# A change to a kernel

A Trainium2 kernel in Tile. Each change is traced through the code before it is run; then its result is given, and at the end why.

## The inputs

From the reference program:

~~~python
kernel_name = 'mk_sandwich_d1_jaxref_r2_48c96b'
~~~

The reference program's inputs, by name, type and shape:

~~~text
L0_attn_r: float32 [8, 2048, 512]
L0_attn_B_re: float32 [64]
L0_attn_B_im: float32 [64]
L0_attn_C_re: float32 [512, 64]
L0_attn_C_im: float32 [512, 64]
L0_attn_P_re: float32 [64]
L0_attn_P_im: float32 [64]
L0_attn_Q_re: float32 [64]
L0_attn_Q_im: float32 [64]
L0_attn_diag_re: float32 [64]
L0_attn_diag_im: float32 [64]
L0_attn_step: float32 [1]
L0_attn_D: float32 [1]
L0_ffn_wf: float32 [512, 512]
L0_ffn_uf: float32 [512, 512]
L0_ffn_bf: float32 [512]
L0_ffn_wi: float32 [512, 512]
L0_ffn_ui: float32 [512, 512]
L0_ffn_bi: float32 [512]
L0_ffn_wc: float32 [512, 512]
L0_ffn_uc: float32 [512, 512]
L0_ffn_bc: float32 [512]
L0_ffn_wo: float32 [512, 512]
L0_ffn_uo: float32 [512, 512]
L0_ffn_bo: float32 [512]
L0_ffn_in_c: float32 [512]
~~~

## The kernel

This version passes the check below. Parts that the changes do not touch are left out, as marked.

~~~python
import math
from contextlib import ExitStack
import numpy as np
import concourse.bass as bass
import concourse.tile as tile
from concourse import mybir
from concourse._compat import with_exitstack
F16 = mybir.dt.float16
F32 = mybir.dt.float32
I32 = mybir.dt.int32
AF = mybir.ActivationFunctionType
ALU = mybir.AluOpType
AX = mybir.AxisListType
PSUM = bass.MemoryType.PSUM
DRAM = bass.MemoryType.DRAM
P = 128
L = 2048
H = 512
NB = 8
NS = 64
NJ = L // P
G = 32
NG = H // G
GB = G * NB
HS = 16
# ... lines 26 to 30 left out
KT = H // P
JF = 4
QC = 4
BP = 2 * P
NQB = NJ // QC
FA11, FA12, FN22, FS1, FS2, FS3, FS4 = range(7)
FB11, FB22, FB21, FT1, FT3, FT2, FT4 = range(7)
UX, UY, UV, UZ = range(4)
FIRST = (((FA11, FB11, UX), (FS2, FT2, UY)), ((FS1, FT1, UV), (FS3, FT3, UZ)))
THEN = ((FA12, FB21, UX), (FN22, FT4, UZ), (FS4, FB22, UV))
# ... lines 41 to 44 left out
def s4_gated_block(ctx, tc, a, dbg=None):
    nc = tc.nc
    V, S, T, Q = nc.vector, nc.scalar, nc.tensor, nc.gpsimd
    dma = nc.sync.dma_start
    const = ctx.enter_context(tc.tile_pool(name="const", bufs=1))
    dram = ctx.enter_context(tc.tile_pool(name="dram", bufs=1, space=DRAM))
    kpad = dram.tile([2, H // HS, 2 * P, HS], F16, name="kpad")
    y_d = dram.tile([NJ, P, H // HS, NB, HS], F32, name="y_d")
    x1_d = dram.tile([NJ, P, NB, H], F32, name="x1_d")
    z_d = dram.tile([NJ, P, NB, H], F32, name="z_d")
    u_d = dram.tile([NJ, P, H], F32, name="u_d")
    wf_d = dram.tile([7, P, 2, 7, 2, BP], F16, name="wf_d")
    uo_d = dram.tile([KT, P, 2, H], F16, name="uo_d")
    cst = const.tile([P, 2 * P + 3 * NJ + 2], F32, name="cst")
    dma(out=cst, in_=a["consts"])
# ... lines 60 to 69 left out
    dma(out=pcol, in_=a["pcol"])
    def col(i):
        return pcol[:, i : i + 1]
    at16 = kp.tile([P, 2, P], F16, name="at16")
    bm16 = kp.tile([P, 2, P], F16, name="bm16")
    aps = kp.tile([P, LEV + 1, 2, P], F16, name="aps")
    ch16 = kp.tile([P, 2, H], F16, name="ch16")
    unsc = const.tile([P, 1], F32, name="unsc")
    def split(hi, lo, src):
        S.activation(hi, src, AF.Copy)
        V.tensor_tensor(lo, src, hi, ALU.subtract)
    nhalf = const.tile([P, NB], F32, name="nhalf")
    V.memset(nhalf, -0.5)
    mu1 = kp.tile([P, NJ, NB], F32, name="mu1")
    rs1 = kp.tile([P, NJ, NB], F32, name="rs1")
    cb = kctx.enter_context(tc.tile_pool(name="cb", bufs=2))
    ectx, mctx, rctx, pctx = ExitStack(), ExitStack(), ExitStack(), ExitStack()
    ce = ectx.enter_context(tc.tile_pool(name="ce", bufs=1))
    cm = mctx.enter_context(tc.tile_pool(name="cm", bufs=1))
    cr = rctx.enter_context(tc.tile_pool(name="cr", bufs=2))
    xp = pctx.enter_context(tc.tile_pool(name="xs", bufs=2, side="right"))
    pm_ = kctx.enter_context(tc.tile_pool(name="pm", bufs=2, space=PSUM))
    with ExitStack() as sctx:
        sp = sctx.enter_context(tc.tile_pool(name="setup", bufs=1, side="right"))
        ps = sctx.enter_context(tc.tile_pool(name="setup_ps", bufs=2, space=PSUM))
        lamb = sp.tile([P, 2 * NS], F32, name="lamb")
        dma(out=lamb, in_=a["lamb"])
        prow = sp.tile([2, 3, 2, NS], F32, name="prow")
        dma(out=prow, in_=a["prow"])
        sg2 = sp.tile([2, 2], F32, name="sg2")
        dma(out=sg2, in_=a["sg2"])
# ... lines 101 to 103 left out
        craw, cs, kk = ck[:, 0], ck[:, 1], ck[:, 2]
        khz = cb.tile([P, 3, H], F16, name="khz", tag="t0", bufs=3)
        kh, zz = khz[:, 0:2], khz[0 : H // HS, 2]
        nc.scalar.dma_start(out=craw, in_=a["ct"])
        V.memset(zz, 0.0)
        for hl in range(2):
            nc.scalar.dma_start(out=kpad[hl, :, 0:P].rearrange("g (i t) h -> g i (t h)", i=4), in_=zz[:, None, :].to_broadcast([H // HS, 4, H]))
# ... lines 111 to 127 left out
        S.activation(dsq, dim, AF.Square)
        S.activation(dsr, dre, AF.Square)
# ... lines 130 to 143 left out
        for q in range(0, NQ, 4):
            ptr = ps.tile([P, 4, P], F32, name="ptr")
            for i in range(4):
                T.transpose(ptr[:, i, :], dcat[:, q + i].rearrange("p c n -> p (c n)"), ident)
            (S.copy if q % 8 else V.tensor_copy)(dT[:, q : q + 4, :], ptr)
        pk = ps.tile([P, NQ, 4], F32, name="pk", tag="ptr")
# ... lines 150 to 160 left out
        def cmul(out, x, y, n, tag):
            w = x.shape[-1]
            t1 = sp.tile([n, 2, w], F32, name="t1" + tag, tag=f"t1_{n}_{w}")
            t2 = sp.tile([n, 2, w], F32, name="t2" + tag, tag=f"t2_{n}_{w}")
            V.tensor_tensor(t1, x, y, ALU.mult)
            V.tensor_tensor(out[:, 0, :], t1[:, 0, :], t1[:, 1, :], ALU.subtract)
# ... lines 167 to 191 left out
        psum_s = ps.tile([8, 2 * NS], F32, name="psum_s", tag="ptr")
# ... lines 193 to 196 left out
        psw = ps.tile([P, P], F32, name="pt")
        for c in range(2):
            T.matmul(psw[:, 0:4], lhsT=s8[:, c].rearrange("p d n -> p (d n)"), rhs=ident[0:8, 4 * c : 4 * c + 4], start=(c == 0), stop=(c == 1))
        cf = sp.tile([P, 4], F32, name="cf")
        V.tensor_scalar(cf[:, 0:1], col(B1), 1.0 / L, None, ALU.mult)
        V.tensor_scalar(cf[:, 1:2], col(B2), sg, 1.0 / L, ALU.mult, ALU.mult)
        V.tensor_scalar(cf[:, 2:3], col(P1), -1.0 / L, None, ALU.mult)
        V.tensor_scalar(cf[:, 3:4], col(P2), nsg, 1.0 / L, ALU.mult, ALU.mult)
        wprod = sp.tile([P, 4], F32, name="wprod")
        V.tensor_tensor(wprod, psw[:, 0:4], cf, ALU.mult)
# ... lines 207 to 239 left out
        V.scalar_tensor_tensor(av[:, 0, :], dgp[:, 0, :], s1i[:, 0, :], tav[:, 0, :], ALU.mult, ALU.subtract)
# ... lines 241 to 258 left out
        pe = ps.tile([P, P], F32, name="pe")
        T.matmul(pe, lhsT=av.rearrange("p c n -> p (c n)"), rhs=bv.rearrange("p c n -> p (c n)"), start=True, stop=True)
        pt = ps.tile([P, P], F32, name="pt")
        T.matmul(pt, lhsT=bv.rearrange("p c n -> p (c n)"), rhs=av.rearrange("p c n -> p (c n)"), start=True, stop=True)
        V.scalar_tensor_tensor(e, ident, dge[:, 0, :], pe, ALU.mult, ALU.add)
        V.scalar_tensor_tensor(e, jmat, dge[:, 1, :], e, ALU.mult, ALU.add)
        V.scalar_tensor_tensor(etr, ident, dge[:, 0, :], pt, ALU.mult, ALU.add)
        V.scalar_tensor_tensor(etr, jmat, ndge, etr, ALU.mult, ALU.add)
        V.tensor_tensor(atr, etr, ident, ALU.add)
        def keep_a(lv, e):
            af = et("af")
            Q.tensor_tensor(af, e, ident, ALU.add)
            split(aps[:, lv, 0, :], aps[:, lv, 1, :], af)
        def double_v(lv, atr):
            n = 1 << lv
            pv = ps.tile([P, P], F32, name="pe")
# ... lines 275 to 277 left out
        for lv in range(1, LEV + 1):
            pe = ps.tile([P, P], F32, name="pe")
            T.matmul(pe, lhsT=atr, rhs=e, start=True, stop=True)
            pt = ps.tile([P, P], F32, name="pt")
            T.matmul(pt, lhsT=e, rhs=atr, start=True, stop=True)
            e2, etr2, atr2 = et("e"), et("etr"), sq16[:, lv]
            V.tensor_tensor(e2, pe, e, ALU.add)
            V.tensor_tensor(etr2, pt, etr, ALU.add)
# ... lines 286 to 288 left out
            atrs.append(atr)
            keep_a(lv, e)
        split(at16[:, 0, :], at16[:, 1, :], atr)
# ... lines 292 to 299 left out
        pm = ps.tile([P, P], F32, name="pt")
# ... lines 301 to 305 left out
        pm2 = ps.tile([P, P], F32, name="pe")
# ... lines 307 to 316 left out
        pb = ps.tile([P, P], F32, name="pt")
        T.transpose(pb, vs, ident)
        split(bm16[:, 0, :], bm16[:, 1, :], pb)
        V.tensor_scalar(cs, craw, nsg, SC, ALU.mult, ALU.mult)
        split(ch16[:, 0, :], ch16[:, 1, :], cs)
        pkk = ps.tile([P, H], F32, name="ptr")
        T.matmul(pkk, lhsT=vs, rhs=cs, start=True, stop=True)
# ... lines 324 to 327 left out
        split(kh[:, 0, :], kh[:, 1, :], kk)
        for hl in range(2):
            dma(out=kpad[hl, :, P : 2 * P].rearrange("g t h -> t g h"), in_=kh[:, hl, :].rearrange("p (g h) -> p g h", h=HS))
    WORDER = (0, 1, 2, 4, 5, 6, 3)
    wjob = {}
    def weight_pieces(w, i):
        sc = SW if w in (0, 1, 2, 3) else SW / 2
        def halves(dst, src, scale):
            S.activation(dst[0], src, AF.Copy, scale=scale)
            V.scalar_tensor_tensor(dst[1], src, scale, dst[0], ALU.mult, ALU.subtract)
        def load():
            wl = wjob[w, i] = FJ.tile([P, 2, H], F32, name="wl")
            dma(out=wl, in_=a["wt"][w].rearrange("(a k) p m -> p k a m", a=2)[:, i])
        def sums(part):
            wl = wjob[w, i]
            a11, a21, a12 = wl[:, 0, 0:BP], wl[:, 0, BP:], wl[:, 1, 0:BP]
            if part == 0:
                ws = wjob["s", w, i] = FJ.tile([P, 4, BP], F32, name="ws")
                V.tensor_tensor(ws[:, 0], a21, wl[:, 1, BP:], ALU.add)
                V.tensor_tensor(ws[:, 2], a11, a21, ALU.subtract)
            else:
                ws = wjob["s", w, i]
                V.tensor_tensor(ws[:, 1], ws[:, 0], a11, ALU.subtract)
                V.tensor_tensor(ws[:, 3], a12, ws[:, 1], ALU.subtract)
        def plain():
            wl = wjob.pop((w, i))
            wr = FJ.tile([P, 3, 2, BP], F16, name="wr")
            halves((wr[:, 0:2, 0], wr[:, 0:2, 1]), wl[:, :, 0:BP], sc)
            halves((wr[:, 2, 0], wr[:, 2, 1]), wl[:, 1, BP:], -sc)
            dma(out=wf_d[WORDER.index(w), :, i, 0:3], in_=wr)
        def summed():
            ws = wjob.pop(("s", w, i))
            wq = FJ.tile([P, 4, 2, BP], F16, name="wq")
            halves((wq[:, :, 0], wq[:, :, 1]), ws, sc)
            dma(out=wf_d[WORDER.index(w), :, i, 3:7], in_=wq)
        return load, lambda: sums(0), lambda: sums(1), plain, summed
    def out_pieces(i):
        def load():
            wl = wjob[7, i] = FJ.tile([P, 2, H], F32, name="wl")
            dma(out=wl, in_=a["wt"][7, 2 * i : 2 * i + 2].rearrange("k p m -> p k m"))
        def split_():
            wl = wjob.pop((7, i))
            wq = FJ.tile([P, 2, 2, H], F16, name="wq")
            S.activation(wq[:, :, 0], wl, AF.Copy, scale=SW / 2)
            V.scalar_tensor_tensor(wq[:, :, 1], wl, SW / 2, wq[:, :, 0], ALU.mult, ALU.subtract)
            dma(out=uo_d[2 * i : 2 * i + 2].rearrange("k p a m -> p k a m"), in_=wq)
        return load, lambda: None, lambda: None, lambda: None, split_
    def first_piece(gt, m):
        un = FJ.tile([P, H], F32, name="un")
        dma(out=un, in_=a["un"][gt, m])
        V.scalar_tensor_tensor(un, un, 1.0, c0r, ALU.mult, ALU.mult, accum_out=puc[:, gt, m : m + 1])
# ... lines 379 to 382 left out
    def lnstat(src, tag):
        n = len(src)
        st = FE.tile([P, n, 6], F32, name="st" + tag)
        mv = FE.tile([P, n, 2], F32, name="mv" + tag, bufs=2)
        rs = FE.tile([P, n], F32, name="rs" + tag, bufs=2)
        for i, v in enumerate(src):
            V.bn_stats(st[:, i], v)
        for i in range(n):
            V.bn_aggr(mv[:, i], st[:, i])
        V.tensor_scalar(rs, mv[:, :, 1], EPS, None, ALU.add)
        return n, mv, rs, tag
    def lnscale(s_, neg=True):
        n, mv, rs, tag = s_
        Q.tensor_tensor(rs, rs, nhalf[:, 0:n], ALU.pow)
        mu = mv[:, :, 0]
        if neg:
            mu = FE.tile([P, n], F32, name="nm" + tag, bufs=2)
            Q.tensor_tensor(mu, mv[:, :, 0], rs, ALU.mult)
            Q.tensor_scalar(mu, mu, -1.0, None, ALU.mult)
        return [(mu[:, i : i + 1], rs[:, i : i + 1]) for i in range(n)]
    xfs = {}
    def forms(q, t, i, xa, pt):
# ... lines 405 to 413 stand in the diff
            S.activation(b1[:, h], pt[h][:, 0:2], AF.Copy)
# ... lines 415 to 422 stand in the diff
        ya = early["y"] = [cb.tile([P, 2, H // HS, 2, HS], F32, name="ya", tag="m", bufs=4) for _ in range(2)]
        xa = cb.tile([P, 2, 2, H], F32, name="xra", tag="t0", bufs=3)
        xb = FJ.tile([P, 2, H], F32, name="xr", tag="wl"), FE.tile([P, 2, H], F32, name="xrb", tag="y")
        for cj in range(QC):
            early[cj] = ya[cj % 2][:, cj // 2], xb[cj // 2] if cj % 2 else xa[:, cj // 2]
        for cj in (0, 2, 1, 3):
            dma(out=early[cj][1], in_=a["r"][0:2, cj * P : (cj + 1) * P].rearrange("t p h -> p t h"))
            dma(out=early[cj][0][:, 0:SE], in_=y_d[cj, :, 0:SE, 0:2])
    def early_y(sl, y):
        v = y.rearrange("p (c b) h -> p c b h", b=NB)
        for i in range(2):
            Q.tensor_copy(early["y"][i][:, :, sl], v[:, i:QC:2, 0:2])
    def early_row(t, parts=(0, 1)):
        st = early.setdefault(("st", t), {})
        def stat(cj):
            y = early[cj][0]
            if t:
                st[cj] = lnstat([y[:, :, t]], "y")
            else:
                sa = st.pop((cj, "a"))
                mv = FE.tile([P, 1, 2], F32, name="mvy", bufs=2)
                rs = FE.tile([P, 1], F32, name="rsy", bufs=2)
# ... lines 445 to 449 left out
        def sum_(cj):
            y, xr = early[cj]
            m, rs = st[cj]
            if t:
                S.activation(y[:, :, t], y[:, :, t], AF.Identity, scale=rs, bias=m)
            else:
                V.tensor_scalar(y[:, :, t], y[:, :, t], m, rs, ALU.subtract, ALU.mult)
            xv = xr[:, t].rearrange("p (g h) -> p g h", h=HS)
            x1 = xr[:, t]
            if t and cj % 2 == 0:
                x1 = FJ.tile([P, H], F32, name="x1e", tag="ws" if cj else "wr")
            early["x1", cj] = x1
            Q.tensor_tensor(x1.rearrange("p (g h) -> p g h", h=HS), y[:, :, t], xv, ALU.add)
        def xstat(cj):
            st[cj] = lnscale(lnstat([early[cj][1][:, t]], "x"), False)[0]
        def xnorm(cj):
            if cj == 1:
                normed["o"] = FJ.tile([P, 2, H], F32, name="xa1", tag="wq")
            x = normed[cj] = normed["o"][:, cj // 2] if cj % 2 else FE.tile([P, H], F32, name="xa", bufs=2)
            V.tensor_scalar(x, early[cj][1][:, t], *st[cj], ALU.subtract, ALU.mult)
        order = [(stat, 0), (stat, 2), (sum_, 0), (stat, 1), (sum_, 2), (stat, 3), (sum_, 1)]
# ... lines 471 to 474 left out
        if 0 in parts and not t:
            for cj in (0, 2, 1, 3):
                sa = st[cj, "a"] = FE.tile([P, 2, 6], F32, name="sa", bufs=4)
                V.bn_stats(sa[:, 0], early[cj][0][:, 0:SE, t])
        if 1 in parts:
# ... lines 480 to 484 left out
    with ExitStack() as cctx:
        px = cctx.enter_context(tc.tile_pool(name="px", bufs=3, space=PSUM, reuse_waits="tile"))
        py = cctx.enter_context(tc.tile_pool(name="py", bufs=3, space=PSUM, reuse_waits="tile"))
        us, xs_, ms, t0s, xgs, pxs, pys, ys = ({} for _ in range(8))
        def stats(j):
            HB, nd = NB // 2, ND[j]
            mv = xp.tile([P, NB, 2], F32, name="mv")
            sm = xp.tile([P, 3, NB], F32, name="sm")
            ve = xp.tile([P, NB], F32, name="ve")
            st = xp.tile([P, NB, 6], F32, name="st")
            xh = []
            for i in range(2):
                tag = ("y", "xg", "y", "xg", "u2")[(2 * j + i) % 5]
                xh.append((cr if tag == "xg" else ce if tag == "u2" else cb).tile([P, HB, H], F32, name="xs", tag=tag, bufs=1 if tag == "u2" else 2))
# ... lines 499 to 503 left out
            na = NB - nd
            for b in range(na):
                jk = xp.tile([P, H], F16, name="jk", bufs=1)
                S.activation(jk, row(nd + b), AF.Copy, accum_out=sm[:, 0, b : b + 1])
            S.mul(sm[:, 1, 0:na], sm[:, 0, 0:na], -1.0 / H)
            for b in range(na):
                jk = xp.tile([P, H], F16, name="jk", bufs=1)
                S.activation(jk, row(nd + b), AF.Square, bias=sm[:, 1, b : b + 1], accum_out=sm[:, 2, b : b + 1])
# ... lines 512 to 516 left out
            xc = xp.tile([P, 2 * G, NB], F32, name="xc")
            for i in range(2):
                bs = slice(i * HB, (i + 1) * HB)
                Q.tensor_tensor(xc[:, :, bs].rearrange("p h b -> p b h"), xh[i][:, :, 0 : 2 * G], mu1[:, j, bs, None].to_broadcast([P, HB, 2 * G]), ALU.subtract)
            V.tensor_tensor(xc, xc, rs1[:, j, None, :].to_broadcast([P, 2 * G, NB]), ALU.mult)
            for g in range(2):
                xv = xc[:, g * G : (g + 1) * G]
                S.activation(us[g][:, j, 0], xv, AF.Copy)
                Q.tensor_tensor(us[g][:, j, 1], xv, us[g][:, j, 0], ALU.subtract)
        def load_x(g):
            us[g] = (cb, cr, ce)[g % 3].tile([P, NJ, 2, G, NB], F16, name="u", tag=f"u{g % 3}", bufs=1)
            for jq in range(NJ // JQ):
                xg = cr.tile([P, JQ, G, NB], F32, name="xg")
                dma(out=xg, in_=a["xr"][jq * JQ : (jq + 1) * JQ, :, g].rearrange("j p h b -> p j h b"))
                xgs[g, jq] = xg
        def norm_x(g, jp, part):
# ... lines 533 to 535 left out
            js = slice(j0, j0 + JP)
            u, xg = us[g], xgs[g, j0 // JQ][:, j0 % JQ : j0 % JQ + JP]
            bc = lambda m: m[:, js, None, :].to_broadcast([P, JP, G, NB])
            if part == 0:
                Q.tensor_tensor(xg, xg, bc(mu1), ALU.subtract)
            elif part == 1:
                V.tensor_tensor(xg, xg, bc(rs1), ALU.mult)
            elif part == 2:
                S.activation(u[:, js, 0], xg, AF.Copy)
            else:
                (V if g == 2 else Q).tensor_tensor(u[:, js, 1], xg, u[:, js, 0], ALU.subtract)
        def chain_in(g, j):
            if j == 0:
                xs_[g] = (ce, cb)[g % 2].tile([P, NJ - 1, 2, GB], F16, name="x", bufs=1)
# ... lines 550 to 556 left out
        def chain_lo(g, j):
# ... lines 558 to 560 left out
            split(x[:, j, 0, :], x[:, j, 1, :], pxt)
# ... lines 562 to 564 left out
        def load_taps(g):
            for sl in (2 * g, 2 * g + 1):
                t0 = cb.tile([P, 2, P, HS], F16, name="t0", bufs=3)
                base = kpad[:, sl, 1 : P + 1, :]
                tap = bass.AP(base.tensor, base.offset, [[HS, P], [2 * P * H, 2], [1, P * HS]])
                dma(out=t0.rearrange("p i t h -> p i (t h)"), in_=tap)
                t0s[sl] = t0
                m = cb.tile([P, 2, P, HS], F16, name="m", bufs=4)
                Q.tensor_copy(m[:, :, 0:4, :], mb[:, :, :, sl * HS : (sl + 1) * HS])
                ms[sl] = m
        def tap_step(sl, lv, k):
            m, n = ms[sl], 1 << lv
            kw = min(n, 512 // HS)
            pmt = pm_.tile([P, 512], F32, name="pmt")
            pv = pmt[:, 0 : kw * HS]
            mm3(pv, lambda i: aps[:, lv, i, :], lambda i: m[:, i, k : k + kw, :].rearrange("p k h -> p (k h)"))
            split(m[:, 0, n + k : n + k + kw, :].rearrange("p k h -> p (k h)"),
                  m[:, 1, n + k : n + k + kw, :].rearrange("p k h -> p (k h)"), pv)
        def tap_steps(g):
            steps = [(lv, k) for lv in range(2, LEV) for k in range(0, 1 << lv, min(1 << lv, 512 // HS))]
            return [(sl, lv, k) for lv, k in steps for sl in (2 * g, 2 * g + 1)]
        def conv_mm(g, hg):
            u, x = us[g], xs_[g]
            if hg % 4 == 0:
                pys[g] = py.tile([P, 4, NJ * NB], F32, name="pyt")
            sl, hm = 2 * g + hg // HS, hg % HS
# ... lines 591 to 593 left out
            mm3(o[:, NB:], lambda i: m[:, i, :, hm], lambda i: x[:, :, i, hg * NB : (hg + 1) * NB], start=False)
        def conv_out(g, c4):
            h4 = c4 * 4 % HS
            sl = (g * G + c4 * 4) // HS
            if h4 == 0:
                ys[sl] = cb.tile([P, NJ * NB, HS], F32, name="y")
            y = ys[sl]
            S.activation(y[:, :, h4 : h4 + 4], pys[g].rearrange("p h c -> p c h"), AF.Gelu, scale=unsc)
            if h4 == HS - 4:
                dma(out=y_d[:, :, sl].rearrange("j p b h -> p j (b h)"), in_=y.rearrange("p (j b) h -> p j (b h)", b=NB))
        def weights(w):
            i = WORDER.index(w)
            wts[w] = (FW if i < 2 else FV if i == 2 else FT).tile([P, 2, 7, 2, BP], F16, name=f"w{w}", bufs=1)
            d = dma(out=wts[w], in_=wf_d[i])
        def conv_last(g):
            u, x = us[g], xs_[g]
            yt = {}
            for j0, j1, hn in ((0, JF, HS), (JF, NJ, 4)):
                n = j1 - j0
                for sl in (2 * g, 2 * g + 1):
                    t0, m = t0s[sl], ms[sl]
                    if j0 == 0:
                        yt[sl] = cb.tile([P, NJ * NB, HS], F32, name="y")
                    y = yt[sl][:, j0 * NB : j1 * NB]
                    for h0 in range(0, HS, hn):
                        pyt = py.tile([P, hn, n * NB], F32, name="pyt")
                        for hm in range(h0, h0 + hn):
                            hg = sl % 2 * HS + hm
                            o, c = pyt[:, hm - h0], NB if j0 == 0 else 0
                            mm3(o, lambda i: t0[:, i, :, hm], lambda i: u[:, j0:j1, i, hg, :], stop=False)
                            mm3(o[:, c:], lambda i: m[:, i, :, hm],
                                lambda i: x[:, max(j0 - 1, 0) : j1 - 1, i, hg * NB : (hg + 1) * NB], start=False)
                        S.activation(y[:, :, h0 : h0 + hn], pyt.rearrange("p h c -> p c h"), AF.Gelu, scale=unsc)
                    if j0 == 0:
                        early_y(sl, yt[sl])
                    dma(out=y_d[j0:j1, :, sl].rearrange("j p b h -> p j (b h)"), in_=y.rearrange("p (j b) h -> p j (b h)", b=NB))
                if j0 == 0:
# ... lines 631 to 637 stand in the diff
        mb = cm.tile([P, 2, 4, H], F16, name="mb")
        for k in range(4):
            pmt = pm_.tile([P, 512], F32, name="pmt")
            lv, src = ((0, None), (0, 0), (1, 0), (1, 1))[k]
            mm3(pmt, lambda i: aps[:, lv, i, :], lambda i: ch16[:, i, :] if src is None else mb[:, i, src, :])
            split(mb[:, 0, k, :], mb[:, 1, k, :], pmt)
        for g in range(2):
            us[g] = (cb, cr, ce)[g % 3].tile([P, NJ, 2, G, NB], F16, name="u", tag=f"u{g % 3}", bufs=1)
        for j in range(NJ):
            stats(j)
            for g in range(2):
                if j < NJ - 1:
                    chain_in(g, j)
                    chain_step(g, j)
        for g in range(2):
            load_taps(g)
            for st_ in tap_steps(g):
                tap_step(*st_)
        pctx.close()
        jobs = [weight_pieces(w, i) for w in WORDER for i in range(2)] + [out_pieces(i) for i in range(2)]
        firsts = [(gt, m) for gt in range(3) for m in range(KT)]
        JS = (2, 5, 8, 12)
        work = {}
        def at(g, s_, f):
            work.setdefault((g, s_), []).append(f)
# ... lines 663 to 676 left out
        for g in range(NG):
            nxt, nn = g + 1 < NG, g < NG - 2
            ahead = g > 0 and nxt
            if g == 1:
                FJ = ctx.enter_context(tc.tile_pool(name="fj", bufs=1, side="right", reuse_waits="tile"))
                c0r = FJ.tile([P, H], F32, name="c0r")
                dma(out=c0r, in_=a["c0r"])
                puc = FJ.tile([P, 3, KT], F32, name="puc")
            if g == NG - 2:
                rctx.close()
                FW = ctx.enter_context(tc.tile_pool(name="fw", bufs=1, side="right", reuse_waits="tile"))
                for w in range(2):
                    weights(w)
            if not nxt:
                ectx.close()
                FV = ctx.enter_context(tc.tile_pool(name="fv", bufs=1, side="right", reuse_waits="tile"))
                FE = ctx.enter_context(tc.tile_pool(name="fe", bufs=1, side="right", reuse_waits="tile"))
                fcol = FE.tile([P, 4, KT], F32, name="fcol")
            with tc.manual_schedule(engines=MAN if nxt else MAN | {mybir.EngineType.SP}):
# ... lines 696 to 703 left out
                if not nxt:
# ... lines 705 to 708 left out
                    weights(2)
# ... lines 710 to 719 left out
                            norm_x(g + 2, *norms.pop(0))
                    conv_mm(g, 2 * s_)
                    if ahead and s_ < NJ - 1:
                        chain_hi(g + 1, s_)
                    conv_mm(g, 2 * s_ + 1)
                    if ahead and s_ < NJ - 1:
                        chain_lo(g + 1, s_)
                    if ahead and 1 <= s_ <= 12:
                        tap_step(*taps[s_ - 1])
                    if ahead and s_ < NJ - 2:
                        chain_in(g + 1, s_ + 1)
                    for f in work.get((g, s_), ()):
                        f()
                conv_out(g, NJ // 2 - 1)
    kctx.close()
    FT = ctx.enter_context(tc.tile_pool(name="ft", bufs=1, reuse_waits="tile"))
    pu = ctx.enter_context(tc.tile_pool(name="pu", bufs=3, space=PSUM, reuse_waits="tile"))
    pq_ = ctx.enter_context(tc.tile_pool(name="pq", bufs=1, space=PSUM, reuse_waits="tile"))
    xrs, xas, cds, units, gates, us_, cfs, heads = {}, {}, {}, {}, {}, {}, {}, {}
# ... lines 739 to 761 stand in the diff
        src = xa if q or t > 1 else [early["x1", i + 2 * h] for h in range(2)]
        def load():
            for h in range(2):
                x = FE.tile([P, H], F32, name="xa", bufs=2)
                if src is xa:
                    dma(out=x, in_=x1_d[QC * q + i + 2 * h, :, t])
                xa.append(x)
        def stat():
            s_.append(lnstat(src, "x"))
        def scale():
            s_.extend(lnscale(s_.pop()))
        def norm():
            for x, v, (nm, rs) in zip(xa, src, s_):
# ... lines 775 to 782 stand in the diff
        for j, (f, b, d, k, i) in enumerate(n):
            bank = d // 2
            T.matmul(u[:, d], lhsT=w(f, b, i == 1, k), rhs=x(f, b, i == 2, k), start=opens and bank not in seen,
                     stop=stop and j == len(n) - 1, skip_group_check=True)
            seen.add(bank)
    def views(key):
        q, t, kind, n = key
        xf = xfs[q, t]
        if kind == "z":
            cs = slice(n * P, (n + 1) * P)
            return (lambda f, b, l, k: xf[:, b, int(l), k, cs], lambda f, b, l, k: wts[3][:, k, f, int(l)]), None
        ms = slice(n * P, (n + 1) * P)
        w, uw, cf = wts[kind], wts.get(4 + kind), cfs.get((q, t - 1))
        return ((lambda f, b, l, k: w[:, k, f, int(l), ms], lambda f, b, l, k: xf[:, b, int(l), k]),
                (lambda f, b, l, k: uw[:, k, f, int(l), ms], lambda f, b, l, k: cf[k][:, b, int(l)]))
    def places(key, prods):
        return [(f, b, {UV: UZ, UZ: UV}.get(d, d) if key[2] == "z" else d) for f, b, d in prods]
    def part_a(key):
        q, t, kind, n = key
        z = kind == "z"
        u = units[key] = pu.tile([P, 4, BP], F32, name="u")
# ... lines 804 to 807 left out
        if z:
            if n == 0:
                gates["z"] = FJ.tile([P, 2, BP], F32, name="zc", tag="un")
            c22 = gates["z"][:, n]
        else:
            g = gates[key] = FJ.tile([P, 4, BP], F32, name="gate2", tag="wq") if kind == 2 else FT.tile([P, 4, BP], F32, name=f"gate{kind}")
# ... lines 814 to 816 left out
        u2s.append(key)
        S.activation(u2, u[:, UX], AF.Copy)
# ... lines 819 to 821 left out
        V.tensor_tensor(u[:, 2:4], u[:, 2:4], u2[:, None].to_broadcast([P, 2, BP]), ALU.add)
    def part_b(key):
# ... lines 824 to 826 left out
        mms(u, places(key, THEN), *wx, False, z or not t)
        if z:
            zt, zc = FT.tile([P, 3, BP], F32, name="zt"), gates["z"]
            S.activation(zt[:, 0], u[:, UX], AF.Copy)
            S.activation(zt[:, 1:3], u[:, 2:4], AF.Copy)
            def store():
                o = z_d[QC * q + n, :, t], z_d[QC * q + n + 2, :, t]
                dma(out=o[0], in_=zt[:, 0:2].rearrange("p a b -> p (a b)"))
                dma(out=o[1][:, 0:BP], in_=zt[:, 2])
                dma(out=o[1][:, BP:], in_=zc[:, n])
            return store
        if t:
            mms(u, THEN, *wc, False, True)
        g = gates[key]
        bs = (bias if t else bias0)[:, kind]
        act = lambda o, s_, b: S.activation(o, s_, AF.Tanh, scale=gsc[kind], bias=b)
        act(g[:, 2], g[:, 2], bs[:, n + 2 : n + 3])
        act(g[:, 0:2], u[:, 0:3:2], bs[:, n : n + 1])
        act(g[:, 3], u[:, UZ], bs[:, n + 2 : n + 3])
# ... lines 846 to 852 stand in the diff
            cds[q, n] = FT.tile([P, 4, BP], F32, name=f"cd{n}")
        cd = cds[q, n]
        for h in range(2):
            hs = slice(2 * h, 2 * h + 2)
            if t == 0:
                V.tensor_scalar(f[:, hs], f[:, hs], 1.0, c0d[:, n + 2 * h : n + 2 * h + 1], ALU.add, ALU.mult)
            else:
                V.scalar_tensor_tensor(f[:, hs], f[:, hs], 1.0, cd[:, hs], ALU.add, ALU.mult)
            V.scalar_tensor_tensor(cd[:, hs], f[:, hs], 0.5, ig[:, hs], ALU.mult, ALU.add)
        ts = f
# ... lines 863 to 875 stand in the diff
            if end:
                u4 = FE.tile([P, KT, 2, H], F16, name="uw", tag="xf")
                dma(out=u4, in_=uo_d.rearrange("k p a m -> p k a m"))
                uws.extend(u4[:, k] for k in range(KT))
                return
            for i, (pool, tag) in enumerate(((FJ, "wl"), (FE, "y"))):
                u2 = pool.tile([P, 2, 2, H], F16, name="uw", tag=tag)
                dma(out=u2, in_=uo_d[2 * i : 2 * i + 2].rearrange("k p a m -> p k a m"))
                uws.extend(u2[:, k] for k in range(2))
        def load_b():
            bo = FE.tile([P, H], F32, name="bo", tag="xa", bufs=2) if end else FT.tile([P, H], F32, name="bo", tag="x1r", bufs=2)
            dma(out=bo, in_=a["bo"])
            uws.append(bo)
        def sums(cj):
            cf, i, cs = cfs[q, NB - 1], cj // 2, slice(cj % 2 * P, (cj % 2 + 1) * P)
            if end and cj % 2:
                u = us[cj - 1]
# ... lines 893 to 899 stand in the diff
        def out(cj):
            p_ = us[cj][:, cj % 2]
            if end:
                V.scalar_tensor_tensor(p_, uws[KT], SW, p_, ALU.mult, ALU.add)
                us_[QC * q + cj] = p_
            else:
                u_ = FT.tile([P, H], F32, name="u_", tag="zr", bufs=4)
                S.activation(u_, p_, AF.Copy)
                if cj == 0:
                    S.mul(uws[KT], uws[KT], SW)
                Q.tensor_tensor(u_, u_, uws[KT], ALU.add)
                uo.append(u_)
        def store():
# ... lines 913 to 919 stand in the diff
            if c not in us_:
                us_[c] = FJ.tile([P, H], F32, name="ur", tag="wr")
                dma(out=us_[c], in_=u_d[c])
            s_["z"] = FT.tile([P, H], F32, name="zr", bufs=4)
            dma(out=s_["z"], in_=z_d[c, :, t])
        def sum_():
            Q.tensor_tensor(s_["z"], s_["z"], us_[c], ALU.add)
        def gate():
            S.activation(s_["z"], s_["z"], AF.Tanh, scale=1.0 / SW)
        def stat():
            s_["s"] = lnstat([s_["z"]], "h")
        def scale():
            s_["s"] = lnscale(s_["s"])[0]
        def load_x():
            s_["x"] = FT.tile([P, H], F32, name="x1r", bufs=2)
            dma(out=s_["x"], in_=x1_d[c, :, t])
        def out():
            nm, rs = s_["s"]
            S.activation(s_["z"], s_["z"], AF.Identity, scale=rs, bias=nm)
            Q.tensor_tensor(s_["x"], s_["x"], s_["z"], ALU.add)
        def store():
            dma(out=a["out"][c, :, t], in_=s_["x"])
        return load, sum_, gate, stat, scale, load_x, out, store
    def tail(q, cj, tp, n):
        c, s_ = QC * q + cj, {}
        def load():
            w = (3, 1, 5, 2, 6, 0)[n // 3]
            if n % 3 == 0:
                tails[w] = (FW if w < 2 else FV if w == 2 else FT).tile([P, 3, 2, H], F32, name="zz", tag=f"w{w}", bufs=1)
            s_["z"] = tails[w][:, n % 3]
            dma(out=s_["z"], in_=z_d[c, :, 2 * tp : 2 * tp + 2])
        def load_x():
# ... lines 952 to 954 left out
            elif i < 3:
                if i == 0:
                    tails[4] = FT.tile([P, 3, 2, H], F32, name="xw", tag="w4", bufs=1)
                s_["x"] = tails[4][:, i]
            else:
                s_["x"] = (FJ, FJ, FE, FT, FJ, FT)[i - 3].tile([P, 2, H], F32, name="xx", tag=("wl", "ws", "y", "gate1", "wq", "gate0")[i - 3])
            dma(out=s_["x"], in_=x1_d[c, :, 2 * tp : 2 * tp + 2])
        def sum_():
            for i in range(2):
                z = s_["z"][:, i]
                V.tensor_tensor(z, z, us_[c], ALU.add)
                S.activation(z, z, AF.Tanh, scale=1.0 / SW)
        def stat():
            s_["s"] = lnscale(lnstat([s_["z"][:, i] for i in range(2)], "h"))
        def norm():
            for i, (nm, rs) in enumerate(s_["s"]):
                S.activation(s_["z"][:, i], s_["z"][:, i], AF.Identity, scale=rs, bias=nm)
# ... lines 972 to 975 left out
        def store():
            dma(out=a["out"][c, :, 2 * tp : 2 * tp + 2], in_=s_["x"])
        return load, load_x, sum_, stat, norm, out, store
    tails = {}
    gsc = (0.5 / SW, 0.5 / SW, 1.0 / SW)
    bias = FE.tile([P, 3, KT], F32, name="bias")
    bias0 = FE.tile([P, 3, KT], F32, name="bias0")
    c0d = FE.tile([P, KT], F32, name="c0d")
    V.tensor_scalar(bias[:, 0:2], fcol[:, 0:2], 0.5, None, ALU.mult)
    V.tensor_copy(bias[:, 2], fcol[:, 2])
    V.tensor_scalar(c0d, fcol[:, 3], 2.0, None, ALU.mult)
    for gt in range(3):
        V.scalar_tensor_tensor(bias0[:, gt], puc[:, gt], 1.0 if gt == 2 else 0.5, bias[:, gt], ALU.mult, ALU.add)
    u2p, u2s = FJ.tile([P, 2, BP], F32, name="u2p", tag="c0r"), []
    todo = {}
    def put(fs, base, ps):
        for f, p in zip(fs, ps):
            todo.setdefault(base + p, []).append(f)
    def go(p):
        for f in todo.pop(p, ()):
            f()
    steps = [(q, t) for q in range(NQB) for t in range(NB)]
# ... lines 998 to 1028 stand in the diff
                put(head(q - 1, r // NB, r % NB), b, [1 + 3 * i + d for d in (0, 2, 4, 6, 8, 9, 10, 12)])
    with tc.manual_schedule(engines=MAN | {mybir.EngineType.SP}):
        before = None
        for n, (q, t) in enumerate(steps):
            zs = [(q, t, "z", i) for i in range(2)]
            gs = [(q, t, gt, mp) for mp in range(2) for gt in (1, 2, 0)]
            def finish(key, p):
                st_ = part_b(key)
                if st_:
                    put([st_], p, [1])
            for sl, key in enumerate(zs + gs if n else gs[:5] + zs + gs[5:]):
                p = 16 * n + 2 * sl
                part_a(key)
                go(p)
                late = n and t and sl == 2
                if sl == 3 and n and t:
                    finish(zs[1], p + 1)
                    before = gs[0]
                if before and not late:
                    finish(before, p + 1)
                if not late:
                    before = key
                go(p + 1)
# ... lines 1052 to 1060 stand in the diff
_CONSTS = {}
def _constants():
    if not _CONSTS:
        th = np.pi * (np.arange(L).reshape(P, NJ)) / L
        c = np.cos(th)
        c.reshape(-1)[L // 2] = 0.0
        s = np.sin(th)
        eye = np.eye(P)
        jm = np.zeros((P, P))
        jm[:NS, NS:] = -np.eye(NS)
        jm[NS:, :NS] = np.eye(NS)
        sgn = np.concatenate([-np.ones(NS), np.ones(NS)])[:, None]
        _CONSTS["consts"] = np.concatenate([eye, jm, c, s, -c, sgn, -sgn], axis=1).astype(np.float32)
        _CONSTS["sg2"] = np.array([[1.0, 0.0], [-1.0, 0.0]], np.float32)
    return _CONSTS
def _arrays(d):
    g = lambda n: np.asarray(d[n], dtype=np.float32)
    a = dict(_constants())
    dup = lambda v: np.concatenate([v, v])
    pair = lambda u, v: np.concatenate([u, v])
# ... lines 1081 to 1091 left out
    r = g("L0_attn_r").reshape(NB, NJ, P, NG, G)
    a["xr"] = r[:, :, ::-1].transpose(1, 2, 3, 4, 0)
    a["rr"] = g("L0_attn_r").reshape(NB, NJ, P, H)[:, :, ::-1].transpose(1, 2, 0, 3)
    w = np.stack([g("L0_ffn_" + n) for n in ("wf", "wi", "wc", "wo", "uf", "ui", "uc", "uo")])
    a["wt"] = w.transpose(0, 2, 1).reshape(8, KT, P, H)
    a["fcol"] = np.stack([g("L0_ffn_" + n).reshape(KT, P) for n in ("bf", "bi", "bc", "in_c")]).transpose(2, 0, 1)
    a["un"] = np.stack([g("L0_ffn_" + n) for n in ("uf", "ui", "uc")]).reshape(3, KT, P, H)
# ... lines 1099 to 1102 left out
def kernel(**inputs):
# ... lines 1104 to 1108 left out
    a["out"] = nc.dram_tensor("out", (NJ, P, NB, H), F32, kind="ExternalOutput").ap()
# ... lines 1110 to 1112 left out
    return np.ascontiguousarray(r.results[0]["out"].transpose(2, 0, 1, 3)).reshape(NB, L, H)
~~~

## The check

Each version is built for the chip and then run in the instruction-level simulator with its race detector on. The run must end, and the outputs must be finite and agree with the reference within bounds. A version can fail by a data race, a semaphore race, a deadlock, NaN or inf, wrong values, a read of memory that it has not written, or a refusal by the build. The simulator fills memory that was never written with NaN and refuses most reads of bytes that still belong to an earlier tile. Tile gives a tile its slot at its first write; tiles of one tag take their slots in the order in which the code first writes them, while other ready work may be reordered; a deadlock over slots is found when the kernel is built. The race detector takes semaphore waits and drains, with what follows from them, as order. Queue order serves between TensorE's matmuls and transposes, except in the row-tile case below; on another engine it does not order a compute instruction's write after an earlier compute instruction's read, whatever the distance. It also counts as data races, when nothing orders them, two engines on one PSUM bank and 32-partition quadrant, reads included; two matmuls from different row tiles of one tiling mode into one bank and quadrant; and two Pool instructions in which different Q7 cores both read or both write the same 16 partitions, the cores being counted from each operand's start partition. A wait on an engine's compute instruction covers its earlier compute instructions. Most reads of SBUF or PSUM bytes last written under another tensor's name are refused, padding included.

## Change 1, to the kernel above

~~~diff
--- before.py
+++ after.py
@@ -405,9 +405,6 @@
         for h in range(2):
             for k in range(KT):
                 T.transpose(pt[h][:, k], xa[h][:, k * P : (k + 1) * P], ident)
-        if i == 0:
-            xfs[q, t] = (FT if t % 2 else FE).tile([P, 7, 2, 2, BP], F16, name="xf")
-        xf, cs = xfs[q, t], slice(i * P, (i + 1) * P)
         b1 = FJ.tile([P, 2, 2, P], F32, name="b1", tag="un")
         ts = FJ.tile([P, 4, 2, P], F32, name="ts", tag="ws")
         for h in range(2):
@@ -415,8 +412,13 @@
         V.tensor_tensor(ts[:, 0:2], pt[1].rearrange("p (a k) c -> p a k c", a=2), b1, ALU.subtract)
         V.tensor_tensor(ts[:, 2], pt[1][:, 2:4], ts[:, 0], ALU.subtract)
         V.tensor_tensor(ts[:, 3], ts[:, 2], pt[0][:, 2:4], ALU.subtract)
-        for f, src in ((slice(0, 3, 2), pt[0].rearrange("p (a k) c -> p a k c", a=2)), (1, pt[1][:, 2:4]), (slice(3, 7), ts)):
-            split(xf[:, f, 0, :, cs], xf[:, f, 1, :, cs], src)
+        def halves():
+            if i == 0:
+                xfs[q, t] = (FT if t % 2 else FE).tile([P, 7, 2, 2, BP], F16, name="xf")
+            xf, cs = xfs[q, t], slice(i * P, (i + 1) * P)
+            for f, src in ((slice(0, 3, 2), pt[0].rearrange("p (a k) c -> p a k c", a=2)), (1, pt[1][:, 2:4]), (slice(3, 7), ts)):
+                split(xf[:, f, 0, :, cs], xf[:, f, 1, :, cs], src)
+        return halves
     early, normed = {}, {}
     SE = H // HS - 4
     def early_tiles():
@@ -631,7 +633,7 @@
                     early_row(0, (1,))
             for i in range(2):
                 pt = [pm_.tile([P, KT, P], F32, name="pmt") for _ in range(2)]
-                forms(0, 0, i, [normed[i], normed[i + 2]], pt)
+                forms(0, 0, i, [normed[i], normed[i + 2]], pt)()
             early_row(1)
             for cj in range(QC):
                 dma(out=x1_d[cj, :, 0], in_=early[cj][1][:, 0])
@@ -739,23 +741,39 @@
     def prep(q, tp, cj, first):
         c, s_ = QC * q + cj, {}
         def load():
-            s_["y"] = (FT if first else FE).tile([P, H // HS, 2, HS], F32, name="y", tag="cd1" if first else "y")
-            dma(out=s_["y"], in_=y_d[c, :, :, 2 * tp : 2 * tp + 2])
+            if first == 2:
+                s_["y"] = [FT.tile([P, H // HS, HS], F32, name="y1", tag="zr", bufs=4) for _ in range(2)]
+                for t in range(2):
+                    dma(out=s_["y"][t], in_=y_d[c, :, :, 2 * tp + t])
+                return
+            y = (FT if first else FE).tile([P, H // HS, 2, HS], F32, name="y", tag="cd1" if first else "y")
+            dma(out=y, in_=y_d[c, :, :, 2 * tp : 2 * tp + 2])
+            s_["y"] = [y[:, :, t] for t in range(2)]
         def load_x():
-            s_["x"] = (FT if first else FJ).tile([P, 2, H], F32, name="xr", tag="cf1" if first else "wl")
-            dma(out=s_["x"], in_=a["r"][2 * tp : 2 * tp + 2, c * P : (c + 1) * P].rearrange("t p h -> p t h"))
+            if first == 2:
+                s_["x"] = [FT.tile([P, H], F32, name="xr1", tag="zr", bufs=4) for _ in range(2)]
+                for t in range(2):
+                    dma(out=s_["x"][t], in_=a["r"][2 * tp + t, c * P : (c + 1) * P])
+                return
+            x = s_["xx"] = (FT if first else FJ).tile([P, 2, H], F32, name="xr", tag="cf1" if first else "wl")
+            dma(out=x, in_=a["r"][2 * tp : 2 * tp + 2, c * P : (c + 1) * P].rearrange("t p h -> p t h"))
+            s_["x"] = [x[:, t] for t in range(2)]
         def stat():
-            s_["s"] = lnstat([s_["y"][:, :, t] for t in range(2)], "y")
+            s_["s"] = lnstat(s_["y"], "y")
         def scale():
             s_["s"] = lnscale(s_["s"])
         def sum_():
             y, xr = s_["y"], s_["x"]
             for t, (nm, rs) in enumerate(s_["s"]):
-                yv, xv = y[:, :, t], xr[:, t].rearrange("p (g h) -> p g h", h=HS)
+                yv, xv = y[t], xr[t].rearrange("p (g h) -> p g h", h=HS)
                 S.activation(yv, yv, AF.Identity, scale=rs, bias=nm)
                 Q.tensor_tensor(xv, yv, xv, ALU.add)
         def store():
-            dma(out=x1_d[c, :, 2 * tp : 2 * tp + 2], in_=s_["x"])
+            if first == 2:
+                for t in range(2):
+                    dma(out=x1_d[c, :, 2 * tp + t], in_=s_["x"][t])
+            else:
+                dma(out=x1_d[c, :, 2 * tp : 2 * tp + 2], in_=s_["xx"])
         return load, load_x, stat, scale, sum_, store
     def turn(q, t, i):
         xa, s_ = [], []
@@ -775,8 +793,8 @@
                 S.activation(x, v, AF.Identity, scale=rs, bias=nm)
         def split_():
             pt = pq_.tile([P, 2, KT, P], F32, name="pt")
-            forms(q, t, i, xa, [pt[:, h] for h in range(2)])
-        return load, stat, scale, norm, split_
+            xa[:] = [forms(q, t, i, xa, [pt[:, h] for h in range(2)])]
+        return load, stat, scale, norm, split_, lambda: xa[0]()
     def mms(u, prods, w, x, opens, stop):
         seen = set()
         n = [(f, b, d, k, i) for f, b, d in prods for k in range(2) for i in range(3)]
@@ -846,7 +864,7 @@
         if kind == 2:
             V.scalar_tensor_tensor(g, gates.pop((q, t, 1, n)), 1.0, g, ALU.add, ALU.mult)
         elif kind == 0:
-            state(q, t, n)
+            return state(q, t, n)
     def state(q, t, n):
         f, ig = gates.pop((q, t, 0, n)), gates.pop((q, t, 2, n))
         if t == 0:
@@ -863,13 +881,17 @@
         V.tensor_tensor(ts[:, 0:2], cd[:, 1:3], cd[:, 0:2], ALU.subtract)
         V.tensor_tensor(ts[:, 2], cd[:, 2], ts[:, 0], ALU.subtract)
         V.tensor_tensor(ts[:, 3], ts[:, 2], cd[:, 3], ALU.subtract)
-        cf = FT.tile([P, 7, 2, BP], F16, name=f"cf{n}", bufs=2 - n)
-        cfs.setdefault((q, t), []).append(cf)
-        parts = ((0, cd[:, 0]), (slice(3, 5), ts[:, 0:2]), (slice(5, 7), ts[:, 2:4]), (slice(1, 3), cd[:, 2:4]))
-        for fs, src in parts:
-            S.activation(cf[:, fs, 0], src, AF.Copy)
-        for fs, src in parts:
-            V.tensor_tensor(cf[:, fs, 1], src, cf[:, fs, 0], ALU.subtract)
+        def halves():
+            cf = FT.tile([P, 7, 2, BP], F16, name=f"cf{n}", bufs=2 - n)
+            cfs.setdefault((q, t), []).append(cf)
+            parts = ((0, cd[:, 0]), (slice(3, 5), ts[:, 0:2]), (slice(5, 7), ts[:, 2:4]), (slice(1, 3), cd[:, 2:4]))
+            for fs, src in parts:
+                S.activation(cf[:, fs, 0], src, AF.Copy)
+            for fs, src in parts:
+                V.tensor_tensor(cf[:, fs, 1], src, cf[:, fs, 0], ALU.subtract)
+        if n:
+            return halves()
+        return halves
     def last(q):
         end, uws, uo, us = q == NQB - 1, [], [], {}
         def load():
@@ -893,7 +915,7 @@
             else:
                 u = pu.tile([P, 4, BP], F32, name="u").rearrange("p (a b) c -> p a (b c)", a=2)
             us[cj] = u
-            ps = [(k, b) for k in range(KT) for b in (((FB11,) if i == 0 else (FB11, FT1)) if k < 2 else ((FB21,) if i == 0 else (FB22,)))]
+            ps = [(k, b) for k in ((0, 2, 1, 3) if end else range(KT)) for b in (((FB11,) if i == 0 else (FB11, FT1)) if k < 2 else ((FB21,) if i == 0 else (FB22,)))]
             for n, (k, b) in enumerate(ps):
                 mm3(u[:, cj % 2], lambda l: cf[k % 2][:, b, l, cs], lambda l: uws[k][:, l],
                     start=(n == 0), stop=(n == len(ps) - 1))
@@ -913,7 +935,8 @@
             for cj in range(QC):
                 dma(out=u_d[QC * q + cj], in_=uo[cj])
         one = lambda f, cj: lambda: f(cj)
-        return [load, load_b] + [one(f, cj) for cj in range(QC) for f in (sums, out)] + ([] if end else [store])
+        each = [one(f, cj) for cj in range(QC) for f in (sums, out)]
+        return [load, load_b] + (each[::2] + each[1::2] if end else each + [store])
     def head(q, cj, t):
         c, s_ = QC * q + cj, {}
         def load():
@@ -998,31 +1021,32 @@
     pairs = [(q, tp) for q in range(NQB) for tp in range(NB // 2)]
     chunks = [(g, cj) for g in range(1, len(pairs)) for cj in (0, 2, 1, 3)]
     at_ = lambda *p: [tuple(range(i, i + 6)) for i in p]
-    when = [(0, p) for p in at_(2, 7, 9)] + [(1, p) for p in at_(1, 6)]
+    when = [(0, (0, 0, 3, 4, 5, 6)), (0, (0, 0, 5, 6, 7, 8)), (0, (9, 9, 11, 12, 13, 14))] + [(1, p) for p in at_(1, 6)]
+    PA, PB = (5, 5, 7, 8, 10, 11), (12, 12, 16, 17, 19, 20)
     for n, (q, t) in enumerate(steps):
         if n > 1 and t:
-            when += [(n, p) for p in at_(1, 6, *((11,) if t in (2, 3) or n == 4 else ()))]
+            when += [(n, p) for p in (at_(5, 10, 15) if t in (2, 3) or n == 4 else at_(5, 10) if t == NB - 1 else (PA, PB))]
     end = last(NQB - 1)
     rows = [tail(NQB - 1, cj, tp, 4 * cj + tp) for cj in range(QC) for tp in range(NB // 2)]
     def early_store():
         for cj in range(QC):
             dma(out=x1_d[cj, :, 1], in_=early["x1", cj])
-    put([lambda: weights(3), early_store] + [lambda w=w: weights(w) for w in (5, 6, 4)], 0, (0, 1, 4, 7, 10))
+    put([early_store] + [lambda w=w: weights(w) for w in (3, 5, 6, 4)], 0, (1, 1, 4, 10, 12))
     for n, (q, t) in enumerate(steps):
         b = 16 * n
         if n + 1 < len(steps):
-            ps = ((2, 5, 6, 7, 8), (9, 10, 11, 12, 13)) if n else ((0, 1, 2, 3, 5), (5, 6, 7, 8, 9))
+            ps = ((2, 5, 6, 7, 8, 9), (9, 10, 11, 12, 13, 14)) if n else ((0, 1, 2, 3, 5, 6), (5, 6, 7, 8, 9, 10))
             for i in range(2):
                 put(turn(*steps[n + 1], i), b, ps[i])
         if q and t == 0:
-            put(last(q - 1), b, (-2, 4, 3, 5, 5, 7, 7, 9, 13, 14, 15))
+            put(last(q - 1), b, (-1, 4, 3, 5, 5, 7, 7, 9, 13, 14, 15))
         if n == len(steps) - 1:
             put(end[:2], b, (2, 3))
             for i in range(3):
                 put(rows[i][:2], b, (8 + 2 * i, 9 + 2 * i))
         for (gp, cj), (n_, p) in zip(chunks, when):
             if n_ == n:
-                put(prep(*pairs[gp], cj, n == 0 and cj != 1), b, p)
+                put(prep(*pairs[gp], cj, (1, 0, 2)[cj] if n == 0 else 0), b, p)
         if q and t:
             for i in range(5 if t < 5 else 4):
                 r = 5 * t - 5 + i - max(t - 5, 0)
@@ -1052,9 +1076,11 @@
         part_b(before)
         for p in sorted(todo):
             go(p)
-        for f in end[2:]:
+        for f in end[2:6]:
             f()
         for n in range(len(rows) + 5):
+            if n % 4 == 0 and n < len(rows):
+                end[6 + n // 4]()
             for st_, d in ((0, -3), (1, -3), (6, 5), (2, 1), (3, 2), (4, 3), (5, 3)):
                 if 0 <= n - d < len(rows) and (st_ > 1 or n - d > 2):
                     rows[n - d][st_]()
~~~

### Trace

1. Hunks, in order.
 - `forms`: `b1` (FJ "un"), `ts` (FJ "ws") and the reads feeding them stay. The `xf` allocation and the splits move into a returned `halves`, which later reads `pt` and `ts`.
 - `conv_last`: calls the result at once.
 - `prep`: new mode `first == 2`, with four FT tiles of tag "zr" (bufs 4).
 - `turn`: a sixth piece runs `halves`.
 - `part_b` returns `state(...)`. `state` defers the cf0 writes for mp 0 and runs them at once for mp 1.
 - `last`: at the end, k order (0,2,1,3) and all sums before all outs.
 - Schedule: new `when`, weights, turn and `last` positions, and the `first` selector.
 - Tail: `end[2:6]`, then `end[6 + n // 4]()`.

2. Do `pt`, `ts` and `xf` survive the deferral?
 - For n >= 1, i=0 has split_ at 8 and halves at 9. i=1 has load 9, split_ 13, halves 14.
 - `pt` is pq_ bufs=1, 4096 B, two banks; with pu at 3 x 2 banks that makes 8. Its next first write is at 13, after the reads at 9.
 - At n=0 the pairs are 5/6 and 9/10.
 - "ws" has the same two writers. Its older tenant `x1e` (cj 2) is read by `early_store` at 1 and by the i=0 norm at 3, both before split_ at 5.
 - `xf` for step n+1 takes the slot of step n-1, whose last product (gs[5]) is issued in `part_b` at sl 0 of step n, before 9. The i=1 halves at 14 precede the next step's sl 0.
 - `xa[:] = [forms(...)]` evaluates `forms` first, and `halves` does not read `xa`. Closed.

3. Tag "un": does `b1` take the slot while `zc` still awaits its store?
 - With t > 0, `finish(zs[1], p + 1)` at sl 3 puts the store at 8, behind split_ in that list.
 - ACT then waits for a DMA issued later in code, but by SP. That DMA needs `zt` and `zc`, which ACT and VectorE produced at sl 3 or earlier.
 - SP work between them at position 8: prep has only `scale` there (PA, or at_(5)), or `stat` at n=1 (at_(1, 6)); the head positions 1+3i+{0,9,12} and their carries give 0,1,3,4,6,7,9,10,13; `last` loads only at -1 and 4, the end's at 2 and 3.
 - Nothing on SP ahead of the store depends on ACT work after `b1`, so no cycle forms.
 - The n=0 z1 store lands at 16, with no prep piece there, since the n=0 preps end at 14.

4. Deferred cf0.
 - For n >= 1, gs[2] is at sl 4 and finished at sl 5 with p+1 = 11, so `put([st_], p, [1])` gives 12. That is run by `go(p)` at sl 6.
 - At n=0, gs[2] is at sl 2 and finished at sl 3, giving 8, run at sl 4.
 - `ts = f` is the gate0 tile. The next gate0 is `part_a(gs[5])` at sl 7, later in both cases. `cd0` is next written a step later.
 - Append order: cf0 at 12, cf1 at the next step's sl 0, so `cfs[q, t]` stays [cf0, cf1]. The first use of U products is by gs keys from sl 2.
 - mp 1 executes `return halves()`, which yields None, so `if st_` skips it. The final bare `part_b(before)` is gs[5], so nothing is lost.
 - `last(0)` reads the step 7 cf0 until n=8 p 13, while the step 8 cf0 is written at p 12. bufs=2 gives the other slot.

5. `prep` at n=0.
 - The chunks are cj 0, 2, 1, giving `first` 1, 2, 0.
 - cj 0: "cd1" and "cf1" (4096 B in 4096 and 7168), done at 6. cd1 and cf1 are first needed at n=1 sl 0.
 - cj 2: y1 x 2 and xr1 x 2 fill exactly four zr slots of 2048 B, stored at 8. Other users of zr (`last`, `head`) start at n=8.
 - cj 1: FE "y" and FJ "wl" at 9. The early x1 tiles there are read last by the i=1 norm at 8.
 - Shapes: `y_d[c, :, :, 2 * tp + t]` is [128,32,16], as is y1. `a["r"][...]` is [128,512]. VectorE, ACT and Pool touch only SBUF here.

6. Does a store in x1_d now come after the `turn` load that reads it? Chunk 4(g-1)+k belongs to pair g. k=0,1 are needed before step 2g-1 position 2, and k=2,3 before position 9.
 - Counts per step: n=0: 3, 1: 2, 2: 3, 3: 3, 4: 3, 5: 2, 6: 2, 7: 2, 9: 2, 10: 3, 11: 3, and so on. These equal the old counts; 68 entries cover 60 chunks.
 - g=1: stores at 6, 8, 14 and n=1 p 6, all in time.
 - g=2: chunk 5 is stored at n=2 p 10. Chunk 7, the third of n=2, is stored at p 20, i.e. n=3 p 4, before 9.
 - g=5: 17 is stored at n=7 p 4; 18 and 19 at n=7 p 10 and 15, before n=9.
 - g=6: 21 (PB of n=9) is stored at n=10 p 4, before n=11 p 2. 23 is stored at n=10 p 15, before n=11 p 9.
 - g=10: 37 at n=18 p 4, 39 at n=18 p 15, before n=19.
 - g=14: 53 at n=26 p 4, 55 at p 15.
 - g=15: 59 at n=28 p 4, before n=29 p 9.
 - Every store precedes its load in code, so the DRAM tile's dependency is real.

7. Overlap of preps in the single "y" and "wl" slots.
 - PA sums at 10 and stores at 11; PB loads at 12.
 - PB stores at next p 4, and the next prep loads at 5.
 - For at_(5,10,15), each load_x at 11 or 16 follows the store at 10 or 15.
 - t = 7 uses at_(5,10), with the last store at 15. `last` loads at -1, the same position, but is put in a later n iteration and so sits behind it. It then holds "wl" and "y" to p 13 of a t=0 step, which has no prep.

8. Weights: w3 is issued at 1 and read from sl 5 (p 10) of n=0. w5, w6 and w4 come at 4, 10 and 12, before U products at n=1.

9. End.
 - k order (0,2,1,3) keeps `start` on the first and `stop` on the last; each cj sums the same terms in its own bank of two pu tiles.
 - `end` = load, load_b, sums 0..3, out 0..3. `end[6 + n // 4]` runs out(cj) at n = 4cj, and the first `sum_` of that chunk's rows runs at 4cj+1.
 - bo (FE "xa") stays until out(3) at n=12. Tail tiles use w3, w1, w5, w2, w6, w0, w4, "wl", "ws", "y", gate1, "wq", gate0, never "xa".
 - `out` has one PSUM tensor input, `p_`, beside SBUF `uws[KT]`. The Trainium skill's PSUM page allows VectorE one PSUM tensor input, and the 4-byte output is legal there.
 - For q below the end, `each + [store]` reproduces the old order.

10. Weighing. No printed line gives a read before its write, a slot reused before its last reader without a wait, or a changed value. The riskiest new access is the x1_d store pushed to position 20 of a step. It is closed by the counts in step 6, where the tightest (chunk 7, n=3 p 4) precedes the load at p 9. The deferred read of gate0 is closed by `part_a(gs[5])` falling at sl 7. The forecast is a pass. The remaining doubt is the left-out lines of `part_a` and the SP order around tag "un".

Verdict before the run: it passes the check (chance of passing: 88 in 100).

### Result

The version passed the check. It also gave the right result on a Trainium2 chip.

## Why change 1 passed

A near version deadlocked:

~~~text
DeadlockException: Deadlock detected!
Tile b1_9799 (needed by I-9801, InstActivation from kernel.py::411) is waiting for a slot of tag 'un' of pool 'fj' (bufs=1); all of that tag's slots are held by zc_9782.
Tile u_9903 (needed by I-9904, InstMatmult from kernel.py::803) is waiting for a slot of tag 'u' (without tag= or offset=, a tile's tag is its name) of pool 'pu' (bufs=3); all of that tag's slots are held by u_9688, u_9757, u_9842.
If the tiles on a line above must be live at the same time, raise bufs= for their tag or give some of them another tag.
  line 1136, in kernel: with tile.TileContext(nc, **TCKW) as tc:
~~~

From that version to this one:

~~~diff
--- before.py
+++ after.py
@@ -1036,5 +1036,5 @@
         b = 16 * n
         if n + 1 < len(steps):
-            ps = ((2, 5, 6, 7, 8, 9), (9, 10, 11, 12, 13, 14)) if n else ((0, 1, 2, 3, 5, 6), (5, 6, 7, 8, 10, 11))
+            ps = ((2, 5, 6, 7, 8, 9), (9, 10, 11, 12, 13, 14)) if n else ((0, 1, 2, 3, 5, 6), (5, 6, 7, 8, 9, 10))
             for i in range(2):
                 put(turn(*steps[n + 1], i), b, ps[i])
~~~

The tightest place is tag "un" of pool `fj` at n=0. It has one slot (bufs=1), used by `b1` in `forms` and by `zc` in `part_a`. The order there is `gs[:5] + zs + gs[5:]`, so `zs[0]` is at sl 5. `part_a(key)` runs before `go(p)`, so `zc` is made at position 10, ahead of every piece of position 10. Its last reader is the store of `zs[1]`: `finish` at 15, `put([st_], p, [1])` at 16.

This version has `(5, 6, 7, 8, 9, 10)`: `split_` runs at 9, so `b1` is written, and read by the `ts` subtraction, before `zc` is made. `halves` at 10 reads only `pt` and `ts`, so it may follow.

The near version's `(5, 6, 7, 8, 10, 11)` puts `split_` at 10. Its message has `b1_9799`, an activation, waiting for tag 'un' held by `zc_9782`. The store that would free `zc` needs `zt`, copied by ScalarE in `part_b(zs[1])`, later in the manual order than the blocked activation, so the cycle is closed. The matmul waiting for tag 'u' is likely a consequence.

The rule, that a held slot of a single-slot tag deadlocks the build when its release depends on work behind its waiter in the manual order, fits the message. The order comes from the code; the line writing `zc` first is not printed, but the message shows it holding the slot.

The trace in hindsight. Step 3 asked the right question about tag "un" but answered it for t > 0. For n=0 it noted only the store at 16 and did not set `b1` at 9 against `zc` at 10, although step 2 had the pair "9/10". That one-position margin decides the case, so the pass was reached with the main risk only half closed.

Step 10 is false in "the tightest (chunk 7, n=3 p 4) precedes the load at p 9". That gap is 5 positions; chunk 3 is stored at n=1 p 6 before its load at n=1 p 9, a gap of 3.

The result settles the doubt over the SP order around "un" and the left-out lines of `part_a` for this version. It also passed on the chip.

To carry over. When a piece that first writes a single-slot tag is rescheduled in a manual order, compare its position, first step included, with where the tag's other tile is made and where that tile's last reader is issued. If it falls between them, check whether that reader depends on work behind the waiting instruction.
